# A change to a kernel

A Trainium2 kernel in raw Bass. Each change is traced through the code before it is run; then its result is given, and at the end why.

## The inputs

From the reference program:

~~~python
kernel_name = 'mk_adaln_ffn_d2_seqx_r4_a8d78d'
~~~

The reference program's inputs, by name, type and shape:

~~~text
x: float32 [8, 512, 256]
itok_B_0_3: int32 [8]
itok_B_0_8: int32 [8]
L0_cond_lora_A: float32 [4, 16, 256]
L0_cond_lora_B: float32 [4, 256, 16]
L0_cond_lang_embed: float32 [4, 256]
L0_ffn_clip_x: float32 [1]
L0_ffn_clip_down: float32 [1]
L0_ffn_w_gate: float32 [704, 256]
L0_ffn_w_up: float32 [704, 256]
L0_ffn_w_down: float32 [256, 704]
L1_cond_W1: float32 [10, 256, 64]
L1_cond_b1: float32 [10, 64]
L1_cond_W2: float32 [10, 64, 256]
L1_cond_b2: float32 [10, 256]
L1_cond_gamma: float32 [10, 256]
L1_cond_beta: float32 [10, 256]
L1_ffn_Wr: float32 [256, 9]
L1_ffn_Wg: float32 [9, 256, 704]
L1_ffn_Wu: float32 [9, 256, 704]
L1_ffn_Wd: float32 [9, 704, 256]
~~~

## The kernel

This version passes the check below. Parts that the changes do not touch are left out, as marked.

~~~python
from contextlib import ExitStack
import concourse.bass as bass
from concourse import mybir
P = 128
T = 4096
H = 256
I = 704
NB = 8
E = 9
REG = T + P
TILES = T * 2 // P + E - 1
DUMMY = E * REG
ROWS = DUMMY + P
PAY = 260
EW = 4 * I + 6 * H
MAGIC = 12582912.0
ALU = mybir.AluOpType
ACT = mybir.ActivationFunctionType
F32 = mybir.dt.float32
BF16 = mybir.dt.bfloat16
I32 = mybir.dt.int32
F16 = mybir.dt.float16
AX = mybir.AxisListType.X
AXY = mybir.AxisListType.XY
RMAX = bass.bass_isa.ReduceOp.max
CW = [P] * 5 + [I - 5 * P]
PW = [2 * I, 2 * I, 6 * H]
EXPO = 0x7F800000
SLOT = 6 * H
class Queues:
    def __init__(self, nc, ctx):
        self.nc, self.ctx = nc, ctx
        self.lists = {k: [] for k in ("pe", "act", "dve", "pool", "sp")}
        self.sems, self.count = {}, {}
        self.seen = {k: {} for k in self.lists}
    def wait(self, eng, marks):
        for name, value in marks:
            if self.seen[eng].get(name, 0) < value:
                self.seen[eng][name] = value
                s = self.sems[name]
                self.lists[eng].append(lambda e, s=s, v=value: e.wait_ge(s, v))
    def put(self, eng, name, waits, build, by=1):
        self.wait(eng, [w for w in waits if w is not None])
        if name is None:
            self.lists[eng].append(build)
            return None
        if name not in self.sems:
            self.sems[name] = self.ctx.enter_context(self.nc.semaphore("s_" + name))
            self.count[name] = 0
        self.count[name] += by
        s = self.sems[name]
        self.lists[eng].append(lambda e: build(e).then_inc(s, by))
        return (name, self.count[name])
    def dma(self, eng, name, waits, build):
        return self.put(eng, name, waits, build, 16)
def build_program(nc, x, xT, id0, id1, loraA, loraB, emb, clips, wg, wu, wd, W1, b1, W2, b2, gam, bet,
                  Wr, Wg, Wu, Wd, out):
    ctx = ExitStack()
    with ctx:
        q = Queues(nc, ctx)
        put, dma = q.put, q.dma
        Ws = nc.dram_tensor("halves", (E, P, EW), F32, kind="Internal").ap()
        Xs = nc.dram_tensor("rows", (ROWS, PAY), F32, kind="Internal").ap()
        big = ctx.enter_context(nc.sbuf_tensor("big", [P, E * EW], F32))
        small = ctx.enter_context(nc.sbuf_tensor("small", [P, 14000], F32))
        ps = ctx.enter_context(nc.psum_tensor("ps", [P, 8, 512], F32))
# ... lines 67 to 69 left out
        def carve(base, at, shape, dt=F32):
            n = 1
            for s in shape:
                n *= s
            words = n if dt not in (BF16, F16) else (n + 1) // 2
            v = base[:, at[0]:at[0] + words]
            at[0] += words
            if dt != F32:
                v = v.bitcast(dt)
            if dt in (BF16, F16):
                v = v[:, 0:n]
            if len(shape) == 2:
                v = v.rearrange("p (a b) -> p a b", a=shape[0])
            if len(shape) == 3:
                v = v.rearrange("p (a b c) -> p a b c", a=shape[0], b=shape[1])
            return v
        a = [0]
        ident = carve(small, a, [P])
        onesf = carve(small, a, [P])
        identb = carve(small, a, [P], BF16)
        tri = carve(small, a, [P], BF16)
        onesb = carve(small, a, [P], BF16)
        D4 = carve(small, a, [4, E])
        RB = carve(small, a, [E])
        base = carve(small, a, [E])
        mhalf = carve(small, a, [2])
        pcol = carve(small, a, [1])
        io72 = carve(small, a, [TILES])
        offI = carve(small, a, [TILES], I32)
        rowI = carve(small, a, [TILES], I32)
        rowF = carve(small, a, [TILES])
        slotF = carve(small, a, [TILES])
        ids = carve(small, a, [16], I32)
        cl = carve(small, a, [2])
        sig = carve(small, a, [2])
        sc = carve(small, a, [16])
        swg = carve(small, a, [3, 6])
        rwg = carve(small, a, [3, 6])
        cs = carve(small, a, [2, 6])
        mx = carve(small, a, [NB])
        hmx = carve(small, a, [NB])
        SD = carve(small, a, [H])
        wdT = carve(small, a, [6, H], BF16)
# ... lines 113 to 121 left out
        AT = carve(small, a, [NB, 32])
        BT = carve(small, a, [NB, H])
        embS = carve(small, a, [NB, 2])
        tT = carve(small, a, [2, 512])
        xq = carve(small, a, [2, 1024], BF16)
# ... lines 127 to 130 left out
        dg = carve(small, a, [P])
        assert a[0] <= 14000, a
        a = [common]
        W1S = carve(small, a, [3, P])
# ... lines 135 to 139 left out
        hq = carve(big, a7, [2, 6, 256], BF16)
        x1 = carve(big, a7, [3, 512])
# ... lines 142 to 161 left out
        pk = carve(small, a, [8])
        OH = carve(small, a, [2, 36], BF16)
# ... lines 164 to 166 left out
        GE = carve(small, a, [TILES, E])
        GA = carve(small, a, [TILES, E])
# ... lines 169 to 171 left out
        U = [carve(small, a, [TILES]) for _ in range(3)]
# ... lines 173 to 195 left out
        k0 = put("pool", "const", [], lambda e: e.memset(ident, 0.0))
# ... lines 197 to 200 left out
        k0 = put("pool", "const", [], lambda e: e.memset(padT, 0.0))
# ... lines 202 to 215 left out
        k0 = put("pool", "const", [k0], lambda e: e.iota(padT[:, 259:260].bitcast(I32), [[0, 1]], base=T,
                 channel_multiplier=1))
# ... lines 218 to 221 left out
        kedge = put("dve", "edge", [], lambda e: e.memset(stu[64:128, 5, :], 1.0))
        pieces = [(e_, j) for e_ in (4, 5, 6, 7, 8, 0, 1, 2, 3) for j in range(3)]
        EARLY = 12
        hl, stored = {}, {}
        def slot_in(n):
            o = n * SLOT if n < EARLY else 8 * 3072 + ((n - EARLY) % 3) * SLOT
            return bigf[:, o:o + PW[pieces[n][1]]]
        def col(v, n):
            c = 3 * pieces[n][0] + pieces[n][1]
            return v[:, c:c + 1]
        def halves_out(n):
# ... lines 233 to 240 left out
            return hi.bitcast(F16), lo.bitcast(F16)
        def half_load(n, waits):
            e_, j = pieces[n]
            v, nm = slot_in(n), f"hl{n if n < EARLY else n % 6}"
            if j < 2:
                hl["in", n] = dma("sp", nm, waits, lambda e: e.dma_start(v, (Wg, Wu)[j][e_]))
            else:
                v3 = v.rearrange("p (c n) -> p c n", c=6)
                dma("sp", nm, waits, lambda e: e.dma_start(v3[:, 0:5, :], Wd[e_, 0:640].rearrange("(c p) n -> p c n", p=P)))
                for r in range(2):
                    hl["in", n] = dma("sp", nm, [], lambda e, r=r: e.dma_start(v3[64 * r:64 * r + 64, 5, :], Wd[e_, 640:704]))
        def half_sum(n, waits, dve=False):
            v = slot_in(n)
            w = PW[pieces[n][1]]
# ... lines 255 to 259 left out
            else:
                m = put("act", "hsum", [hl["in", n], hl.get(("junk",)), *waits], lambda e: e.activation(
                    junk, v, ACT.Abs, accum_out=col(wsum, n)))
                hl["junk",] = m
            m = put("pool", "htop", [m], lambda e: e.partition_all_reduce(col(wtop, n), col(wsum, n), P, RMAX))
            hl["top", n] = m
        def pow2(name, waits, top, un, scl):
            m = put("dve", name, waits, lambda e: e.tensor_scalar(un.bitcast(I32), top.bitcast(I32), EXPO, None, ALU.bitwise_and))
            m = put("dve", name, [m], lambda e: e.tensor_scalar(un, un, 2.0 ** -100, 2.0 ** -14, ALU.max, ALU.mult))
            return put("dve", name, [m], lambda e: e.reciprocal(scl, un))
        def half_scale(n):
            hl["sc", n] = pow2("hsc", [hl["top", n]], col(wtop, n), col(wun, n), col(wsc, n))
        def half_hi(n, waits=()):
            hl["hi", n] = put("act", "hhi", [hl["sc", n], stored.get(n - 4), *waits], lambda e: e.activation(
                halves_out(n)[0], slot_in(n), ACT.Copy, scale=col(wsc, n)))
        def half_lo(n):
            e_, j = pieces[n]
            w = PW[j]
            hi, lo = halves_out(n)
            hl["lo", n] = m = put("dve", "hlo", [hl["hi", n]], lambda e: e.scalar_tensor_tensor(
                lo, slot_in(n), col(wsc, n), hi, ALU.mult, ALU.subtract))
            if j == 2:
                hl["lo", n] = m = put("dve", "hlo", [m], lambda e: e.tensor_copy(lo[64:128, 5 * H:6 * H], hi[64:128, 5 * H:6 * H]))
            if n >= EARLY:
                return
            o = (EARLY + n % 4) * SLOT
            ov = bigf[:, o:o + w].rearrange("p (a n) -> p a n", a=2)
            dv = Ws[e_].rearrange("p (a n) -> p a n", a=2)[:, :, j * I:j * I + w // 2]
            stored[n] = dma("sp", f"hst{n % 4}", [m], lambda e: e.dma_start(dv, ov))
        dma("sp", "ids", [], lambda e: e.dma_start(ids[0:1, 0:8], id0))
        lid = dma("sp", "ids", [], lambda e: e.dma_start(ids[0:1, 8:16], id1))
        def load_w(name, dst, src):
            dma("sp", name, [], lambda e: e.dma_start(dst[:, 0:5, :], src[0:640].rearrange("(c p) h -> p c h", p=P)))
            return dma("sp", name, [], lambda e: e.dma_start(dst[0:64, 5, :], src[640:704]))
# ... lines 294 to 296 left out
        def load_x(b, waits):
            lx.append(dma("sp", f"xin{b % 2}", waits, lambda e: e.dma_start(
                xin[:, b % 2], xT[:, :, 512 * b:512 * b + 512].rearrange("c p n -> p c n"))))
        lora = []
        def load_lora(b):
            def three(e):
                v = e.value_load(ids[0:1, b:b + 1], min_val=0, max_val=3)
                s = q.sems[f"lora{b}"]
                e.dma_start(AT[:, b:b + 1, :], loraA[bass.ds(v, 1)].rearrange("a p k -> p a k")).then_inc(s, 16)
                e.dma_start(BT[0:16, b:b + 1, :], loraB[bass.ds(v, 1)].rearrange("a r d -> r a d")).then_inc(s, 16)
                return e.dma_start(embS[:, b:b + 1, :], emb[bass.ds(v, 1)].rearrange("a p k -> p a k"))
            q.sems[f"lora{b}"] = ctx.enter_context(nc.semaphore(f"s_lora{b}"))
# ... lines 309 to 349 left out
        ev = {}
        turned = {}
        kq = {}
        def quant(j):
            st, landed = ((stg, lg), (stu, lu), (std, ld))[j]
            kq[j] = quant_w(j, st, (6, 6, 2)[j], qd if j == 2 else qg, landed, turned.get(j - 1))
# ... lines 356 to 388 left out
        kmx = expand(0)
        stages = [[], [], []]
        order = iter(range(EARLY))
        kd = None
        for i in range(2, NB + 1):
            stages = [[n for _, n in zip(range(1 if i == 2 else 2), order)], stages[0], stages[1]]
            summed, scaled, split = stages
            if i < NB:
                project(i)
            for n in (2 * i - 2, 2 * i - 1):
                if n < EARLY:
                    half_load(n, [])
            for n in scaled:
                half_scale(n)
            for n in split:
                half_lo(n)
            if i == 3:
                quant(2)
            for n in scaled[0:1]:
                half_hi(n)
            kmx = expand(i - 1)
            for n in scaled[1:]:
                half_hi(n)
            for k, n in enumerate(summed):
                half_sum(n, [kq[1]], k == 1)
            if i <= 3:
                turn(i - 1)
            if i == NB:
                lwr = dma("sp", "wr", [], lambda e: e.dma_start(WrS, Wr))
                lpad = dma("sp", "pad", [k0], lambda e: e.dma_start(out[T:T + P, :], padT[:, 0:H]))
                lpad = dma("sp", "pad", [k0], lambda e: e.dma_start(Xs[DUMMY:DUMMY + P, :], padT))
        ev = ev[2]
        for k in range(2):
            kd = put("dve", "dg", [kq[2], kid, kd], lambda e, k=k: e.tensor_scalar(dg, ident, swg[:, 2, k:k + 1], None, ALU.mult))
            kd = put("pe", "dgp", [kd, ev], lambda e, k=k: e.matmul(ps[:, 6, P * k:P * k + P], onesf, dg, start=True, stop=True))
        ksd = put("dve", "dg", [kd], lambda e: e.tensor_copy(SD, ps[:, 6, 0:H]))
        ksig = put("act", "sig", [lcl], lambda e: e.activation(sig, cl, ACT.Sigmoid))
        def scale(col, parts, mark, n):
            m = put("dve", "sc", [mark], lambda e: e.tensor_reduce(sc[:, col:col + 1], parts, AX, ALU.max))
            m = put("pool", "par", [m], lambda e: e.partition_all_reduce(sc[:, col + 1:col + 2], sc[:, col:col + 1], P, RMAX))
            m = put("dve", "sc", [m, ksig], lambda e: e.tensor_scalar(sc[:, col:col + 1], sc[:, col + 1:col + 2],
                                                                    sig[:, n:n + 1], 1.0 / 127.0, ALU.mult, ALU.mult))
            return put("dve", "sc", [m], lambda e: e.reciprocal(sc[:, col + 1:col + 2], sc[:, col:col + 1]))
        kx = scale(0, mx, kmx, 0)
        for j in range(2):
            kcs = put("dve", "cs", [kx], lambda e, j=j: e.tensor_scalar(cs[:, j, :], swg[:, j, :], sc[:, 0:1], None, ALU.mult))
        S = 16
        first_done = [pc[NB - 1], tdone[NB - 1], cdone[NB - 1]]
        tk = {}
        def mk(kind, s):
            return tk[kind, s] if s >= 0 else None
        def load_l1(b):
            def params(e):
                v = e.value_load(ids[0:1, 8 + b:9 + b], min_val=0, max_val=9)
                r, s_ = b % 3, q.sems[f"par{b % 3}"]
                e.dma_start(W1S[:, r:r + 1, :], W1[bass.ds(v, 1)].rearrange("a p k -> p a k")).then_inc(s_, 16)
                e.dma_start(b1S[0:64, r:r + 1, :], b1[bass.ds(v, 1)].rearrange("a p k -> p a k")).then_inc(s_, 16)
                e.dma_start(W2S[0:64, r:r + 1, :], W2[bass.ds(v, 1)].rearrange("a p k -> p a k")).then_inc(s_, 16)
                e.dma_start(W2S[64:65, r, :], b2[bass.ds(v, 1)]).then_inc(s_, 16)
                e.dma_start(gS[:, r, :], gam[bass.ds(v, 1)].partition_broadcast(P)).then_inc(s_, 16)
                return e.dma_start(bS[:, r, :], bet[bass.ds(v, 1)].partition_broadcast(P))
            name = f"par{b % 3}"
            if name not in q.sems:
                q.sems[name] = ctx.enter_context(nc.semaphore("s_" + name))
                q.count[name] = 0
            q.count[name] += 80
            tk["par", b] = dma("sp", name, [*(first_done if b < 3 else []), mk("beta", 2 * b - 5)], params)
        def load_xk(s):
            tk["xk", s] = dma("sp", f"xk{s % 2}", [*(first_done if s < 2 else []), mk("x1", s - 2)], lambda e: e.dma_start(
                xk[:, s % 2, :].rearrange("p (t n) -> p t n", t=2),
                x[256 * s:256 * s + 256, :].rearrange("(t p) n -> p t n", p=P)))
# ... lines 460 to 462 left out
        for s in range(2):
            load_xk(s)
        xqd, gu_use = {}, {}
        sil, prod, freeu = {}, {}, {}
        def quant_x(b):
            m = put("act", "xm", [kx, cdone[b]], lambda e: e.activation(cT[:, b, :], cT[:, b, :], ACT.Copy, bias=MAGIC,
                                                                       scale=sc[:, 1:2]))
            m = put("dve", "xq", [m, gu_use.get(b - 2)], lambda e: e.tensor_scalar(
                xq[:, b % 2, :], cT[:, b, :], MAGIC + 127.0, MAGIC, ALU.min, ALU.subtract))
            xqd[b] = put("dve", "xq", [m], lambda e: e.tensor_scalar(xq[:, b % 2, :], xq[:, b % 2, :], -128.0, None,
                                                                     ALU.max))
        quant_x(0)
        for n in stages[0]:
            half_scale(n)
        for n in stages[1]:
            half_lo(n)
        for n in stages[0]:
            half_hi(n)
        for n in stages[0]:
            half_lo(n)
        halved = [[hl["lo", 2 * b], hl["lo", 2 * b + 1]] if b < 6 else [stored[2 * b - 4], stored[2 * b - 3]] for b in range(NB)]
        n = 0
        for b in range(NB):
            for c in range(6):
                w, s = P, n % 4
                first = [kz, cdone[NB - 1], ev, ksd, tdone[NB - 1], xqd[b]]
                for j, wT in enumerate((wgT, wuT)):
                    for k in range(2):
                        m = put("pe", "gu", [*first, (sil if j == 0 else freeu).get(n - 4)],
                                lambda e, j=j, k=k, wT=wT, w=w, s=s, b=b, c=c: e.matmul(
                                    ps[0:w, 4 * j + s, :], wT[:, k, P * c:P * c + w],
                                    xq[:, b % 2, 512 * k:512 * k + 512], start=(k == 0), stop=(k == 1)))
                gu_use[b] = m
                sil[n] = put("act", "sil", [m, kcs, prod.get(n - 4)], lambda e, w=w, s=s, c=c: e.activation(
                    sgb[0:w, s, :], ps[0:w, s, :], ACT.Silu, scale=cs[0:w, 0, c:c + 1]))
                if c in (0, 2, 4):
                    freeu[n] = k = put("act", "ub", [m, kcs, prod.get(n - 4)], lambda e, s=s, c=c, n_=n // 2: e.activation(
                        ub[:, n_ % 2, :], ps[:, 4 + s, :], ACT.Copy, scale=cs[:, 1, c:c + 1]))
                    prod[n] = put("pool", "prodp", [k, sil[n], *halved[b]], lambda e, s=s, c=c, b=b, n_=n // 2: e.tensor_tensor(
                        hB[:, b, c, :], ub[:, n_ % 2, :], sgb[:, s, :], ALU.mult))
                    pooled = prod[n]
                else:
                    freeu[n] = prod[n] = put("dve", "prod", [sil[n], m, kedge, *halved[b]], lambda e, w=w, s=s, c=c, b=b: e.scalar_tensor_tensor(
                        hB[0:w, b, c, :], ps[0:w, 4 + s, :], cs[0:w, 1, c:c + 1], sgb[0:w, s, :], ALU.mult, ALU.mult))
                n += 1
                if c == 1 and b + 1 < NB:
                    quant_x(b + 1)
            khm = put("dve", "hmx", [prod[n - 1], pooled], lambda e, b=b: e.tensor_reduce(hmx[:, b:b + 1], hB[:, b], AXY, ALU.max,
                                                                                 apply_absolute_value=True))
        kh = scale(2, hmx, khm, 1)
        ksd = put("dve", "dg", [kh, ksd], lambda e: e.tensor_scalar(SD, SD, sc[:, 2:3], None, ALU.mult))
        l0 = [kh, gu_use[NB - 1], sil[n - 1]]
        wload = []
        def load_expert(e_, a, z, waits):
            at_ = pieces.index((e_, 0))
            wload.append(dma("sp", f"ew{len(wload)}", [*waits, *(stored[at_ + j] for j in range(3))],
                             lambda e: e.dma_start(bigf[:, e_ * EW + a:e_ * EW + z], Ws[e_][:, a:z])))
        def zone_free(n):
            e_, j = pieces[n]
            return None if e_ == 8 else mk("hq", 2 * ((e_ * EW + EW // 2 + j * I + PW[j] // 2 - 1) // 3072) + 1)
        def st_hy(s):
            v = hB[:, s // 2, :, 256 * (s % 2):256 * (s % 2) + 256]
            tk["hy", s] = put("act", "hy", [kh], lambda e: e.activation(v, v, ACT.Copy, bias=MAGIC, scale=sc[:, 3:4]))
        def st_hq(s):
            v = hB[:, s // 2, :, 256 * (s % 2):256 * (s % 2) + 256]
            m = put("dve", "hq", [mk("hy", s), mk("pd", s - 2), *l0], lambda e: e.tensor_scalar(
                hq[:, s % 2], v, MAGIC + 127.0, MAGIC, ALU.min, ALU.subtract))
            tk["hq", s] = put("dve", "hq", [m], lambda e: e.tensor_scalar(
                hq[:, s % 2], hq[:, s % 2], -128.0, None, ALU.max))
        def st_down(s):
            for t in range(2):
                for c in range(6):
                    w = CW[c]
                    tk["pd", s] = put("pe", "pd", [*l0, mk("hq", s), mk("x1", s - 2)], lambda e, t=t, c=c, w=w: e.matmul(
                        ps[:, s % 2, 256 * t:256 * t + 256], hq[0:w, s % 2, c, P * t:P * t + P], wdT[0:w, c, :],
                        start=(c == 0), stop=(c == 5)))
        def st_x1(s):
            v = x1[:, s % 3, :]
            m = put("dve", "x1", [mk("pd", s), ksd, mk("y", s - 3), mk("xst", s - 3)], lambda e: e.tensor_tensor(
                v.rearrange("p (t n) -> p t n", t=2), ps[:, s % 2, :].rearrange("p (t n) -> p t n", t=2),
                SD.rearrange("p (a n) -> p a n", a=1).to_broadcast([P, 2, H]), ALU.mult))
            tk["x1", s] = put("dve", "x1", [m, mk("xk", s)], lambda e: e.tensor_tensor(v, v, xk[:, s % 2, :], ALU.add))
        def st_xst(s):
            v = x1[:, s % 3, :]
            tk["xst", s] = dma("sp", f"xst{s % 3}", [tk["x1", s]], lambda e: e.dma_start(
                out[256 * s:256 * s + 256, :].rearrange("(t p) n -> p t n", p=P), v.rearrange("p (t n) -> p t n", t=2)))
        def st_px(s):
            for t in range(2):
                for k in range(2):
                    m = put("pe", "px", [tk["x1", s], mk("x1T", s - 1)], lambda e, t=t, k=k: e.transpose(
                        ps[:, 2, 256 * k + P * t:256 * k + P * t + P], x1[:, s % 3, 256 * t + P * k:256 * t + P * k + P], ident))
            tk["px", s] = m
        def st_x1T(s):
            tk["x1T", s] = put("act", "x1T", [mk("px", s), mk("hd", s - 2)], lambda e: e.activation(x1T[:, s % 2, :], ps[:, 2, :], ACT.Copy))
        def st_hd(s):
            b = s // 2
            for k in range(2):
                tk["hd", s] = put("pe", "hd", [mk("x1T", s), mk("par", b), mk("relu", s - 1)], lambda e, k=k: e.matmul(
                    ps[0:64, 3, 0:256], W1S[:, b % 3, 64 * k:64 * k + 64], x1T[:, s % 2, 256 * k:256 * k + 256],
                    start=(k == 0), stop=(k == 1)))
        def st_relu(s):
            b = s // 2
            tk["relu", s] = put("act", "relu", [tk["hd", s], mk("par", b), mk("ad", s - 2)], lambda e: e.activation(
                hT1[0:64, s % 2, :], ps[0:64, 3, 0:256], ACT.Relu, bias=b1S[0:64, b % 3, :]))
        def st_ad(s):
            b = s // 2
            for t in range(2):
                tk["ad", s] = put("pe", "ad", [tk["relu", s], kone, mk("par", b), mk("y", s - 1)], lambda e, t=t: e.matmul(
                    ps[:, 4, 256 * t:256 * t + 256], hT1[0:65, s % 2, P * t:P * t + P], W2S[0:65, b % 3, :],
                    start=True, stop=True))
        def st_ln(s):
            r = s % 2
            tk["y", s] = put("dve", "y", [tk["ad", s], mk("gam", s - 2)], lambda e: e.tensor_tensor(
                yb[:, r, :], ps[:, 4, :], x1[:, s % 3, :], ALU.add))
            for t in range(2):
                m = put("dve", "bn", [tk["y", s]], lambda e, t=t: e.bn_stats(st6[:, r, t, :], yb[:, r, 256 * t:256 * t + 256]))
# ... lines 579 to 581 left out
            m = put("dve", "bn", [], lambda e: e.tensor_scalar(vpe[:, r, :], mv[:, r, :, 1], 1e-5, None, ALU.add))
            m = put("pool", "rstd", [m, mk("nrm", s - 2)], lambda e: e.tensor_tensor(
                rstd[:, r, :], vpe[:, r, :], mhalf, ALU.pow))
            tk["rstd", s] = put("pool", "rstd", [m], lambda e: e.tensor_tensor(
                nb[:, r, :], nm[:, r, :], rstd[:, r, :], ALU.mult))
        def st_nrm(s):
            r = s % 2
            for t in range(2):
                tk["nrm", s] = put("act", "nrm", [mk("rstd", s)], lambda e, t=t: e.activation(
                    yb[:, r, 256 * t:256 * t + 256], yb[:, r, 256 * t:256 * t + 256], ACT.Identity,
                    bias=nb[:, r, t:t + 1], scale=rstd[:, r, t:t + 1]))
        def st_aff(s):
            b, r = s // 2, s % 2
            pv = pay[b % 3][:, 2 * r:2 * r + 2, :]
            y3 = yb[:, r, :].rearrange("p (t n) -> p t n", t=2)
            g3 = gS[:, b % 3:b % 3 + 1, :].to_broadcast([P, 2, H])
            b3 = bS[:, b % 3:b % 3 + 1, :].to_broadcast([P, 2, H])
            tk["gam", s] = m = put("pool", "gam", [tk["nrm", s], mk("par", b), mk("sc", b - 3)], lambda e: e.tensor_tensor(
                pv[:, :, 0:H], y3, g3, ALU.mult))
            put("pool", "gam", [], lambda e: e.iota(pv[:, :, 259:260].bitcast(I32), [[P, 2], [0, 1]], base=256 * s,
                                                    channel_multiplier=1))
            tk["beta", s] = put("pool", "gam", [m], lambda e: e.tensor_tensor(pv[:, :, 0:H], pv[:, :, 0:H], b3, ALU.add))
        def st_pl(s):
            b, r = s // 2, s % 2
            pv = pay[b % 3][:, 2 * r:2 * r + 2, :]
            for t in range(2):
                for k in range(2):
                    m = put("pe", "pl", [tk["beta", s], mk("lnT", s - 1)], lambda e, t=t, k=k: e.transpose(
                        ps[:, 5, 256 * k + P * t:256 * k + P * t + P], pv[:, t, P * k:P * k + P], ident))
            tk["pl", s] = m
        def st_lnT(s):
            tk["lnT", s] = put("act", "lnT", [mk("pl", s), mk("lg", s - 2)], lambda e: e.activation(lnT[:, s % 2, :], ps[:, 5, :], ACT.Copy))
        def st_logit(s):
            b, r = s // 2, s % 2
            for t in range(2):
                o = 16 * (2 * r + t)
                for k in range(2):
                    tk["lg", s] = put("pe", "lg", [tk["lnT", s], lwr, mk("L", b - 1)], lambda e, t=t, k=k, o=o: e.matmul(
                        ps[:, 6, o:o + E], lnT[:, r, 256 * k + P * t:256 * k + P * t + P], WrS[:, k, :],
                        start=(k == 0), stop=(k == 1)))
        def bc(v):
            return v.rearrange("p (t a) -> p t a", a=1).to_broadcast([P, 4, E])
        def tt(name, waits, o, i0, i1, op):
            return put("dve", name, waits, lambda e: e.tensor_tensor(o, i0, i1, op))
        def red(name, waits, o, i0, op):
            return put("dve", name, waits, lambda e: e.tensor_reduce(o, i0, AX, op))
        oh1, oh2 = [ohF[:, 36 * k:36 * k + 36].rearrange("p (t n) -> p t n", t=4) for k in range(2)]
        dl, ex = [v[:, 0:36].rearrange("p (t n) -> p t n", t=4) for v in (dlF, exF)]
        posIf = [v.rearrange("p k t -> p (k t)") for v in posI]
        def st_L(b):
            lv = ps[:, 6, 0:64].rearrange("p (t n) -> p t n", t=4)[:, :, 0:E]
            tk["L", b] = put("dve", "rt", [tk["lg", 2 * b + 1], mk("route", b - 1), mk("ex", b - 1)], lambda e:
                             e.tensor_copy(Lg, lv))
        def st_route(b):
            m = tk["L", b]
            m = mm = red("rt", [m], m1, Lg, ALU.max)
            tt("rt", [m], dl, Lg, bc(m1), ALU.subtract)
            m = tt("rt", [], Eq, Lg, bc(m1), ALU.is_equal)
            m = tt("rt", [m], Eq, Eq, D4, ALU.mult)
            m = red("rt", [m], k1, Eq, ALU.max)
            m = tt("rt", [m], oh1, D4, bc(k1), ALU.is_equal)
            m = put("dve", "rt", [m], lambda e: e.scalar_tensor_tensor(L2, oh1, -3.0e38, Lg, ALU.mult, ALU.add))
            m = red("rt", [m], m2, L2, ALU.max)
            md = tt("rt", [m], dlF[:, 36:40], m2, m1, ALU.subtract)
            tk["ex", b] = put("act", "ex", [md], lambda e: e.activation(exF, dlF, ACT.Exp))
            m = tt("rt", [m], Eq, L2, bc(m2), ALU.is_equal)
            m = tt("rt", [m], Eq, Eq, D4, ALU.mult)
            m = red("rt", [m], k2, Eq, ALU.max)
            mo2 = tt("rt", [m], oh2, D4, bc(k2), ALU.is_equal)
            o3 = OH[:, b % 2, :].rearrange("p (t n) -> p t n", t=4)
            tk["oh", b] = tt("rt", [mo2, mk("rk", b - 2)], o3, oh1, oh2, ALU.add)
        def st_rank(b):
            oh = OH[:, b % 2, :]
            for t in range(5):
                o = 9 * t if t < 4 else 64
                for u in range(min(t + 1, 4)):
                    tk["rk", b] = put("pe", "rk", [tk["oh", b], mk("pos", b - 1)], lambda e, t=t, u=u, o=o: e.matmul(
                        ps[:, 7, o:o + 9], tri if u == t else onesb, oh[:, 9 * u:9 * u + 9],
                        start=(u == 0), stop=(u == min(t, 3))))
        def st_route2(b):
            pv = pay[b % 3]
            mb = tt("rt", [tk["rk", b], k0, mk("route", b - 1)], pos, ps[:, 7, 0:36].rearrange("p (t n) -> p t n", t=4),
                    base.rearrange("p (a n) -> p a n", a=1).to_broadcast([P, 4, E]), ALU.add)
            tk["pos", b] = tt("rt", [mb], base, ps[:, 7, 64:73], base, ALU.add)
            mz = red("rt", [tk["ex", b]], Z, ex, ALU.add)
            m4 = tt("rt", [mb], poh.rearrange("p (k t n) -> p k t n", k=2, t=4), ohF.rearrange("p (k t n) -> p k t n", k=2, t=4),
                    pos.rearrange("p (a t) n -> p a t n", a=1).to_broadcast([P, 2, 4, E]), ALU.mult)
            mz = put("dve", "rt", [mz], lambda e: e.reciprocal(pp[:, 0:4], Z))
            m4 = red("rt", [m4], pk, poh.rearrange("p (a n) -> p a n", n=E), ALU.add)
            mz = tt("rt", [mz], pp[:, 4:8], exF[:, 36:40], pp[:, 0:4], ALU.mult)
            put("dve", "rt", [m4, mk("sc", b - 3)], lambda e: e.tensor_copy(posIf[b % 3], pk))
            mz = tt("rt", [mz], ws, pp[:, 0:4], pp[:, 4:8], ALU.add)
            put("dve", "rt", [], lambda e: e.tensor_copy(pv[:, :, 258], pk[:, 0:4]))
            mz = put("dve", "rt", [mz], lambda e: e.reciprocal(rws, ws))
            tk["route", b] = tt("rt", [mz], pv[:, :, 256:258].rearrange("p t k -> p k t"),
                                pp.rearrange("p (k t) -> p k t", k=2),
                                rws.rearrange("p (a t) -> p a t", a=1).to_broadcast([P, 2, 4]), ALU.mult)
        def st_scatter(b, half):
            for t in range(2 * half, 2 * half + 2):
                for k in range(2):
                    tk["sc", b] = dma("pool", f"sc{b % 3}", [tk["route", b], tk["beta", 2 * b + 1]], lambda e, t=t, k=k:
                        e.indirect_dma_start(out=Xs[:, :], out_offset=bass.IndirectOffsetOnAxis(
                            ap=posI[b % 3][:, k, t:t + 1], axis=0), in_=pay[b % 3][:, t, :], in_offset=None))
        for i in range(S + 8):
            def at(lag, f):
                if 0 <= i - lag < S:
                    f(i - lag)
            def piece(lag, f, *more):
                if 0 <= i - lag < 27 - EARLY:
                    f(EARLY + i - lag, *more)
            rb, odd = divmod(i - 6, 2)
            sb, half = divmod(i - 8, 2)
            at(4, st_aff)
            at(1, st_hq)
            at(2, st_x1)
            if not odd and 0 <= rb < NB:
                st_L(rb)
            at(3, st_ln)
            piece(1, half_sum, [])
            at(0, st_hy)
            at(1, st_down)
            at(2, st_px)
            at(2, st_x1T)
            at(2, st_hd)
            at(4, st_pl)
            at(2, st_relu)
            at(4, st_lnT)
            piece(3, half_lo)
            piece(2, half_scale)
            at(3, st_nrm)
            if 0 <= i - 2 < 27 - EARLY:
                half_hi(EARLY + i - 2, [zone_free(EARLY + i - 2)])
            at(2, st_ad)
            at(4, st_logit)
            if 0 <= rb < NB:
                (st_route2 if odd else st_route)(rb)
                if not odd:
                    st_rank(rb)
            if 0 <= sb < NB - 1:
                st_scatter(sb, half)
            if odd and rb == NB - 1:
                st_scatter(rb, 0)
                st_scatter(rb, 1)
            if 2 <= i < S:
                load_xk(i)
            at(2, st_xst)
            piece(0, half_load, [hl.get(("hi", EARLY + i - 3)), hl.get(("lo", EARLY + i - 3)), *l0, ev, xqd[NB - 1]])
            if i == S - 1:
                load_expert(4, 0, 4096, [mk("hq", 13)])
            if i == S:
                load_expert(4, 4096, EW, [mk("hq", S - 1)])
            if i == S + 1:
                load_expert(5, 0, EW, [mk("hq", S - 1), hl["lo", 26]])
            if i == S + 2:
                load_expert(6, 0, EW, [hl["lo", 26]])
            if i == S + 3:
                load_expert(7, 0, EW, [tk["y", S - 1], tk["xst", S - 1], tk["pd", S - 1], tk["x1", S - 1]])
            b = (i - 5) // 2 + 3
            if i >= 5 and i % 2 == 1 and 3 <= b < NB:
                load_l1(b)
        last = NB - 1
        cond_done = [tk["route", last], tk["lg", S - 1], tk["rk", last], tk["ex", last], tk["lnT", S - 1],
                     tk["beta", S - 1], tk["ad", S - 1]]
        cnt, nt, cum, A9, one9, tmp = tt9
        e72, r72, _ = t72
        m = tt("tb", cond_done, cnt, base, RB, ALU.subtract)
        mI = put("dve", "tb", [], lambda e: e.tensor_copy(baseI, base))
        m1_ = put("dve", "tb", [], lambda e: e.memset(one9, 1.0))
        m = put("dve", "tb", [m], lambda e: e.tensor_scalar(tmp, cnt, 1.0 / 128, 127.0 / 256, ALU.mult, ALU.add))
        m = put("dve", "tb", [m], lambda e: e.tensor_scalar(nt, tmp, MAGIC, MAGIC, ALU.add, ALU.subtract))
        ma = put("dve", "tb", [m], lambda e: e.tensor_scalar(A9, nt, -128.0, float(REG), ALU.mult, ALU.add))
        m = put("dve", "tb", [m, m1_], lambda e: e.tensor_tensor_scan(cum, one9, nt, 0.0, ALU.mult, ALU.add))
        c72 = cum.rearrange("p (a n) -> p a n", a=1).to_broadcast([P, TILES, E])
# ... lines 755 to 757 left out
        mr = tt("tb", [m], GA, GE, a72, ALU.mult)
        me = red("tb", [m], e72, GE, ALU.add)
        mr = red("tb", [mr], r72, GA, ALU.add)
        me = put("dve", "tb", [me], lambda e: e.tensor_scalar(e72, e72, float(E - 1), float(2 * EW), ALU.min, ALU.mult))
        me = put("dve", "tb", [me], lambda e: e.tensor_copy(offI, e72))
        mr = put("dve", "tb", [mr], lambda e: e.scalar_tensor_tensor(r72, io72, 128.0, r72, ALU.mult, ALU.add))
        mr = put("dve", "tb", [mr], lambda e: e.tensor_scalar(rowF, r72, float(DUMMY), None, ALU.min))
        ms = put("dve", "tb", [mr], lambda e: e.tensor_scalar(slotF, rowF, pcol, None, ALU.add))
        tab = put("dve", "tb", [mr], lambda e: e.tensor_copy(rowI, rowF))
        for e_ in range(E):
            def padded(e, e_=e_):
                v = e.value_load(baseI[0:1, e_:e_ + 1], min_val=0, max_val=DUMMY - P)
                return e.dma_start(Xs[bass.ds(v, P), :], padT)
            lpad = dma("sp", "pad", [mI], padded)
        mg = me
        put("dve", "tu", [me], lambda e: e.tensor_scalar(GA[:, :, 0:1], GE[:, :, 0:1], -1.0, 1.0, ALU.mult, ALU.add))
        mg = tt("tu", [], GA[:, :, 1:E], GE[:, :, 0:E - 1], GE[:, :, 1:E], ALU.subtract)
        mg = put("dve", "tu", [mg], lambda e: e.tensor_copy(GA[:, :, E - 1], GE[:, :, E - 2]))
        w3 = wun.rearrange("p (n j) -> p j n", j=3)
        for j in range(3):
            mg = tt("tu", [mg], GE, GA, w3[:, j:j + 1, :].to_broadcast([P, TILES, E]), ALU.mult)
            mg = red("tu", [mg], U[j], GE, ALU.add)
        rows_ready = [lpad, tk["sc", last], tk["sc", last - 1], tk["sc", last - 2]]
        out_ready = [lpad] + [mk("xst", s) for s in range(S - 3, S)]
        kidh = put("dve", "identh", rows_ready, lambda e: e.tensor_copy(identh, ident))
        def load_rows(t):
            def rows(e):
                v = e.value_load(rowI[0:1, t:t + 1], min_val=0, max_val=DUMMY)
                return e.dma_start(xs[t % 9], Xs[bass.ds(v, P), :])
            tk["xs", t] = dma("sp", f"xs{t % 9}", [tab, *rows_ready, mk("add", t - 9)], rows)
        def x_bound(t):
            tk["xa", t] = put("act", "xa", [mk("xs", t), mk("xp", t - 3), mk("xc", t - 6)], lambda e: e.activation(
                xh[t % 3][:, 0, :], xs[t % 9][:, 0:H], ACT.Abs, accum_out=xc[t % 6][:, 0:1]))
        def x_scale(t):
            c = xc[t % 6]
            tk["xsc", t] = pow2("xsc", [mk("xa", t), mk("sg", t - 6), mk("hid", t - 6)], c[:, 0:1], c[:, 1:2], c[:, 2:3])
            put("dve", "xc", [tk["xsc", t], mg], lambda e: e.tensor_scalar(c[:, 3:4], c[:, 1:2], U[0][:, t:t + 1], None, ALU.mult))
            tk["xc", t] = put("dve", "xc", [], lambda e: e.tensor_scalar(c[:, 4:5], c[:, 1:2], U[1][:, t:t + 1], None, ALU.mult))
        def x_hi(t):
            tk["xhi", t] = put("act", "xhi", [mk("xsc", t)], lambda e: e.activation(
                xh[t % 3][:, 0, :], xs[t % 9][:, 0:H], ACT.Copy, scale=xc[t % 6][:, 2:3]))
        def x_lo(t):
            tk["xlo", t] = put("dve", "xlo", [mk("xhi", t), mk("xp", t - 3)], lambda e: e.scalar_tensor_tensor(
                xh[t % 3][:, 1, :], xs[t % 9][:, 0:H], xc[t % 6][:, 2:3], xh[t % 3][:, 0, :], ALU.mult, ALU.subtract))
        psx = ps[:, 6, :].bitcast(F16)
        psh = psf[:, 2048:3072].bitcast(F16)
        def turn_rows(t):
            for k in range(4):
                tk["xp", t] = put("pe", "xp", [mk("xlo", t), mk("xhi", t), kidh, mk("xsT", t - 1)], lambda e, k=k: e.transpose(
                    psx[:, P * k:P * k + P], xh[t % 3][:, k // 2, P * (k % 2):P * (k % 2) + P], identh))
        def evac_rows(t):
            tk["xsT", t] = put("dve", "xsT", [mk("xp", t), mk("up", t - 2)], lambda e: e.tensor_copy(
                xsT[t % 2], psx[:, 0:4 * P].rearrange("p (k n) -> p k n", k=4)))
        off = {}
        def proj(t, j, free):
            def first(e):
                off[t] = e.value_load(offI[0:1, t:t + 1], min_val=0, max_val=(E - 1) * 2 * EW)
            if j == 0:
                put("pe", None, [tab], first)
            for h in range(2):
                for n, (k, xp, wp) in enumerate([(k, *c) for k in range(2) for c in ((0, 0), (0, 1), (1, 0))]):
                    m = put("pe", ("gate", "up")[j], [tk["xsT", t], free, *wload, hl["hi", 26], hl["lo", 26]], lambda e, h=h, k=k, xp=xp, wp=wp, n=n: e.matmul(
                        ps[:, 2 * j + h, 0:352], xsT[t % 2][:, 2 * xp + k, :],
                        bigh[:, bass.ds(off[t] + wp * EW + (2 * j + k) * I + 352 * h, 352)], start=(n == 0), stop=(n == 5)))
            tk[("gate", "up")[j], t] = m
        def silu(t):
            tk["sg", t] = put("act", "sg", [tk["gate", t], mk("xc", t), mk("hid", t - 2)], lambda e: e.activation(
                sgE[t % 2].rearrange("p (a n) -> p a n", a=2), ps[:, 0:2, 0:352], ACT.Silu, scale=xc[t % 6][:, 3:4]))
        def times(t):
            tk["hid", t] = put("dve", "hid", [mk("sg", t), mk("up", t), mk("hhi", t - 2), mk("hlo", t - 2)],
                               lambda e: e.scalar_tensor_tensor(
                hid[t % 2].rearrange("p (a n) -> p a n", a=2), ps[:, 2:4, 0:352], xc[t % 6][:, 4:5],
                sgE[t % 2].rearrange("p (a n) -> p a n", a=2), ALU.mult, ALU.mult))
        def h_bound(t):
            tk["ha", t] = put("act", "ha", [mk("hid", t), mk("hp", t - 2), mk("yw", t - 4)], lambda e: e.activation(
                hh[t % 2][:, 0:I], hid[t % 2], ACT.Abs, accum_out=hc[t % 4][:, 0:1]))
        def h_scale(t):
            c = hc[t % 4]
            tk["hsc2", t] = pow2("hsc2", [mk("ha", t), mk("yw", t - 4)], c[:, 0:1], c[:, 1:2], c[:, 2:3])
        def h_hi(t):
            tk["hhi", t] = put("act", "hhi2", [mk("hsc2", t)], lambda e: e.activation(
                hh[t % 2][:, 0:I], hid[t % 2], ACT.Copy, scale=hc[t % 4][:, 2:3]))
        def h_lo(t):
            for o, a_, b_ in ((I, 5 * P, I), (6 * P, 0, 5 * P)):
                tk["hlo", t] = put("dve", "hlo2", [mk("hhi", t), mk("hp", t - 2)], lambda e, o=o, a_=a_, b_=b_: e.scalar_tensor_tensor(
                    hh[t % 2][:, o:o + b_ - a_], hid[t % 2][:, a_:b_], hc[t % 4][:, 2:3], hh[t % 2][:, a_:b_],
                    ALU.mult, ALU.subtract))
        def turn_hid(t):
            for c in range(11):
                tk["hp", t] = put("pe", "hp", [mk("hhi", t), mk("hlo", t), mk("hTa", t - 1), mk("hTb", t - 1)], lambda e, c=c: e.transpose(
                    psh[:, P * c:P * c + P], hh[t % 2][:, P * c:P * c + P], identh))
        def evac_hid_a(t):
            tk["hTa", t] = put("act", "hTa", [mk("hp", t), mk("dn", t - 2), mg], lambda e: e.activation(
                hTE[t % 2][:, 0:8, :], psh[:, 0:1024].rearrange("p (c n) -> p c n", c=8), ACT.Copy))
        def evac_hid_b(t):
            tk["hTb", t] = put("dve", "hTb", [mk("hp", t), mk("dn", t - 2), mg], lambda e: e.tensor_copy(
                hTE[t % 2][:, 8:11, :], psh[:, 1024:1408].rearrange("p (c n) -> p c n", c=3)))
        def down(t):
            terms = [(P, 5, 1, 5)] + [(P, *x) for c in range(5) for x in ((c, 0, c), (c, 1, c), (6 + c, 0, c))] + [(64, 5, 0, 5)]
            for n, (w, hc_, wp, c) in enumerate(terms):
                tk["dn", t] = put("pe", "dn", [mk("hTa", t), mk("hTb", t), mk("yw", t - 1)], lambda e, n=n, w=w, hc_=hc_, wp=wp, c=c: e.matmul(
                    ps[:, 7, 0:H], hTE[t % 2][0:w, hc_, :], bigh[0:w, bass.ds(off[t] + wp * EW + 4 * I + H * c, H)],
                    start=(n == 0), stop=(n == len(terms) - 1)))
# ... lines 861 to 868 left out
        def finish(t):
            tk["yw", t] = put("dve", "yw", [mk("w", t), tk["dn", t], mk("add", t - 3)], lambda e: e.tensor_scalar(
                yw[t % 3], ps[:, 7, 0:H], wt[t % 4][:, 2:3], U[2][:, t:t + 1], ALU.mult, ALU.mult))
            tk["add", t] = dma("pool", "add", [tk["yw", t], mk("add", t - 1), *out_ready], lambda e: e.indirect_dma_start(
                out=out[:, :], out_offset=bass.IndirectOffsetOnAxis(ap=xs[t % 9][:, 259:260].bitcast(I32), axis=0),
                in_=yw[t % 3], in_offset=None, compute_op=ALU.add))
# ... lines 875 to 884 left out
        for t in range(TILES + 2):
            def on(lag, f):
                if 0 <= t - lag < TILES:
                    f(t - lag)
# ... lines 889 to 908 left out
            on(-5, load_rows)
        q.wait("sp", [tk["add", TILES - 1], *out_ready])
        block = ctx.enter_context(nc.Block())
        @block.sync
        def _(e):
            for f in q.lists["sp"]:
                f(e)
        @block.tensor
        def _(e):
            for f in q.lists["pe"]:
                f(e)
        @block.scalar
        def _(e):
            for f in q.lists["act"]:
                f(e)
        @block.vector
        def _(e):
            for f in q.lists["dve"]:
                f(e)
        @block.gpsimd
        def _(e):
            for f in q.lists["pool"]:
                f(e)
def kernel(x, itok_B_0_3, itok_B_0_8, L0_cond_lora_A, L0_cond_lora_B, L0_cond_lang_embed, L0_ffn_clip_x,
# ... lines 933 to 938 left out
    def split(a, k):
        a = np.asarray(a)
        lead, n = a.shape[:-2], a.shape[-1]
        a = a.reshape(*lead, k, 128, n)
        return np.ascontiguousarray(np.swapaxes(a, -3, -2)).reshape(*lead, 128, k * n)
# ... lines 944 to 970 left out
    for name, a in ins.items():
        a = np.ascontiguousarray(a)
        arrays["in_" + name] = a
        aps[name] = nc.dram_tensor("in_" + name, a.shape, mb.dt.from_np(a.dtype), kind="ExternalInput").ap()
    out = nc.dram_tensor("out_0", (4096 + 128, 256), mb.dt.float32, kind="ExternalOutput").ap()
# ... lines 976 to 980 left out
~~~

## The check

Each version is built for the chip and then run in the instruction-level simulator with its race detector on. The run must end, and the outputs must be finite and agree with the reference within bounds. A version can fail by a data race, a semaphore race, a deadlock, NaN or inf, wrong values, a read of memory that it has not written, or a refusal by the build. The simulator fills memory that was never written with NaN and refuses most reads of bytes that still belong to an earlier tile.

## Change 1, to the kernel above

~~~diff
--- before.py
+++ after.py
@@ -94,6 +94,7 @@
         base = carve(small, a, [E])
         mhalf = carve(small, a, [2])
         pcol = carve(small, a, [1])
+        first_silu = carve(small, a, [2])
         io72 = carve(small, a, [TILES])
         offI = carve(small, a, [TILES], I32)
         rowI = carve(small, a, [TILES], I32)
@@ -423,6 +424,7 @@
             kd = put("pe", "dgp", [kd, ev], lambda e, k=k: e.matmul(ps[:, 6, P * k:P * k + P], onesf, dg, start=True, stop=True))
         ksd = put("dve", "dg", [kd], lambda e: e.tensor_copy(SD, ps[:, 6, 0:H]))
         ksig = put("act", "sig", [lcl], lambda e: e.activation(sig, cl, ACT.Sigmoid))
+        put("act", "table", [k0], lambda e: e.activation(first_silu[:, 0:1], pcol, ACT.Silu))
         def scale(col, parts, mark, n):
             m = put("dve", "sc", [mark], lambda e: e.tensor_reduce(sc[:, col:col + 1], parts, AX, ALU.max))
             m = put("pool", "par", [m], lambda e: e.partition_all_reduce(sc[:, col + 1:col + 2], sc[:, col:col + 1], P, RMAX))
@@ -437,6 +439,8 @@
         tk = {}
         def mk(kind, s):
             return tk[kind, s] if s >= 0 else None
+        def scattered_rows(b):
+            return [tk["sc", b, t] for t in range(4)] if b >= 0 else []
         def load_l1(b):
             def params(e):
                 v = e.value_load(ids[0:1, 8 + b:9 + b], min_val=0, max_val=9)
@@ -476,11 +480,8 @@
             half_scale(n)
         for n in stages[1]:
             half_lo(n)
-        for n in stages[0]:
-            half_hi(n)
-        for n in stages[0]:
-            half_lo(n)
-        halved = [[hl["lo", 2 * b], hl["lo", 2 * b + 1]] if b < 6 else [stored[2 * b - 4], stored[2 * b - 3]] for b in range(NB)]
+        def halved(b):
+            return [hl["lo", 2 * b], hl["lo", 2 * b + 1]] if b < 6 else [stored[2 * b - 4], stored[2 * b - 3]]
         n = 0
         for b in range(NB):
             for c in range(6):
@@ -498,15 +499,22 @@
                 if c in (0, 2, 4):
                     freeu[n] = k = put("act", "ub", [m, kcs, prod.get(n - 4)], lambda e, s=s, c=c, n_=n // 2: e.activation(
                         ub[:, n_ % 2, :], ps[:, 4 + s, :], ACT.Copy, scale=cs[:, 1, c:c + 1]))
-                    prod[n] = put("pool", "prodp", [k, sil[n], *halved[b]], lambda e, s=s, c=c, b=b, n_=n // 2: e.tensor_tensor(
+                    prod[n] = put("pool", "prodp", [k, sil[n], *halved(b)], lambda e, s=s, c=c, b=b, n_=n // 2: e.tensor_tensor(
                         hB[:, b, c, :], ub[:, n_ % 2, :], sgb[:, s, :], ALU.mult))
                     pooled = prod[n]
                 else:
-                    freeu[n] = prod[n] = put("dve", "prod", [sil[n], m, kedge, *halved[b]], lambda e, w=w, s=s, c=c, b=b: e.scalar_tensor_tensor(
+                    freeu[n] = prod[n] = put("dve", "prod", [sil[n], m, kedge, *halved(b)], lambda e, w=w, s=s, c=c, b=b: e.scalar_tensor_tensor(
                         hB[0:w, b, c, :], ps[0:w, 4 + s, :], cs[0:w, 1, c:c + 1], sgb[0:w, s, :], ALU.mult, ALU.mult))
                 n += 1
                 if c == 1 and b + 1 < NB:
                     quant_x(b + 1)
+                    if b + 1 >= 5:
+                        half_load(EARLY + b - 4, [xqd[b + 1]])
+                if b == 0 and c == 3:
+                    for k in stages[0]:
+                        half_hi(k)
+                    for k in stages[0]:
+                        half_lo(k)
             khm = put("dve", "hmx", [prod[n - 1], pooled], lambda e, b=b: e.tensor_reduce(hmx[:, b:b + 1], hB[:, b], AXY, ALU.max,
                                                                                  apply_absolute_value=True))
         kh = scale(2, hmx, khm, 1)
@@ -596,7 +604,7 @@
             y3 = yb[:, r, :].rearrange("p (t n) -> p t n", t=2)
             g3 = gS[:, b % 3:b % 3 + 1, :].to_broadcast([P, 2, H])
             b3 = bS[:, b % 3:b % 3 + 1, :].to_broadcast([P, 2, H])
-            tk["gam", s] = m = put("pool", "gam", [tk["nrm", s], mk("par", b), mk("sc", b - 3)], lambda e: e.tensor_tensor(
+            tk["gam", s] = m = put("pool", "gam", [tk["nrm", s], mk("par", b), *scattered_rows(b - 3)], lambda e: e.tensor_tensor(
                 pv[:, :, 0:H], y3, g3, ALU.mult))
             put("pool", "gam", [], lambda e: e.iota(pv[:, :, 259:260].bitcast(I32), [[P, 2], [0, 1]], base=256 * s,
                                                     channel_multiplier=1))
@@ -669,7 +677,7 @@
             mz = put("dve", "rt", [mz], lambda e: e.reciprocal(pp[:, 0:4], Z))
             m4 = red("rt", [m4], pk, poh.rearrange("p (a n) -> p a n", n=E), ALU.add)
             mz = tt("rt", [mz], pp[:, 4:8], exF[:, 36:40], pp[:, 0:4], ALU.mult)
-            put("dve", "rt", [m4, mk("sc", b - 3)], lambda e: e.tensor_copy(posIf[b % 3], pk))
+            put("dve", "rt", [m4, *scattered_rows(b - 3)], lambda e: e.tensor_copy(posIf[b % 3], pk))
             mz = tt("rt", [mz], ws, pp[:, 0:4], pp[:, 4:8], ALU.add)
             put("dve", "rt", [], lambda e: e.tensor_copy(pv[:, :, 258], pk[:, 0:4]))
             mz = put("dve", "rt", [mz], lambda e: e.reciprocal(rws, ws))
@@ -679,9 +687,12 @@
         def st_scatter(b, half):
             for t in range(2 * half, 2 * half + 2):
                 for k in range(2):
-                    tk["sc", b] = dma("pool", f"sc{b % 3}", [tk["route", b], tk["beta", 2 * b + 1]], lambda e, t=t, k=k:
+                    tk["sc", b, t] = dma("pool", f"sc{b % 3}{t}", [tk["route", b], tk["beta", 2 * b + 1]], lambda e, t=t, k=k:
                         e.indirect_dma_start(out=Xs[:, :], out_offset=bass.IndirectOffsetOnAxis(
                             ap=posI[b % 3][:, k, t:t + 1], axis=0), in_=pay[b % 3][:, t, :], in_offset=None))
+                scattered.append(tk["sc", b, t])
+        scattered = []
+        parts = [(e_, k) for e_ in (5, 6, 7) for k in range(3)]
         for i in range(S + 8):
             def at(lag, f):
                 if 0 <= i - lag < S:
@@ -697,8 +708,8 @@
             if not odd and 0 <= rb < NB:
                 st_L(rb)
             at(3, st_ln)
-            piece(1, half_sum, [])
             at(0, st_hy)
+            piece(0, half_sum, [])
             at(1, st_down)
             at(2, st_px)
             at(2, st_x1T)
@@ -706,11 +717,11 @@
             at(4, st_pl)
             at(2, st_relu)
             at(4, st_lnT)
-            piece(3, half_lo)
-            piece(2, half_scale)
+            piece(2, half_lo)
+            piece(1, half_scale)
             at(3, st_nrm)
-            if 0 <= i - 2 < 27 - EARLY:
-                half_hi(EARLY + i - 2, [zone_free(EARLY + i - 2)])
+            if 0 <= i - 1 < 27 - EARLY:
+                half_hi(EARLY + i - 1, [zone_free(EARLY + i - 1)])
             at(2, st_ad)
             at(4, st_logit)
             if 0 <= rb < NB:
@@ -725,23 +736,30 @@
             if 2 <= i < S:
                 load_xk(i)
             at(2, st_xst)
-            piece(0, half_load, [hl.get(("hi", EARLY + i - 3)), hl.get(("lo", EARLY + i - 3)), *l0, ev, xqd[NB - 1]])
-            if i == S - 1:
-                load_expert(4, 0, 4096, [mk("hq", 13)])
+            if EARLY + i + 1 >= EARLY + 3 and EARLY + i + 1 < 27:
+                half_load(EARLY + i + 1, [hl["hi", EARLY + i - 2], hl["lo", EARLY + i - 2]])
+            if i == 12:
+                load_expert(4, 0, 1024, [mk("hq", 11)])
+            if i == 14:
+                load_expert(4, 1024, 4096, [mk("hq", 13)])
             if i == S:
                 load_expert(4, 4096, EW, [mk("hq", S - 1)])
-            if i == S + 1:
-                load_expert(5, 0, EW, [mk("hq", S - 1), hl["lo", 26]])
-            if i == S + 2:
-                load_expert(6, 0, EW, [hl["lo", 26]])
-            if i == S + 3:
-                load_expert(7, 0, EW, [tk["y", S - 1], tk["xst", S - 1], tk["pd", S - 1], tk["x1", S - 1]])
+            while i > S and scattered and parts:
+                e_, k = parts[0]
+                if e_ == 7 and i < S + 3:
+                    break
+                parts.pop(0)
+                load_expert(e_, 1536 * k, min(1536 * k + 1536, EW), [scattered.pop(0), mk("hq", S - 1), hl["lo", 26],
+                            *([tk["y", S - 1], tk["xst", S - 1], tk["pd", S - 1], tk["x1", S - 1]] if e_ == 7 else [])])
+            scattered.clear()
             b = (i - 5) // 2 + 3
             if i >= 5 and i % 2 == 1 and 3 <= b < NB:
                 load_l1(b)
         last = NB - 1
+        assert not parts
         cond_done = [tk["route", last], tk["lg", S - 1], tk["rk", last], tk["ex", last], tk["lnT", S - 1],
                      tk["beta", S - 1], tk["ad", S - 1]]
+        put("act", "table", cond_done, lambda e: e.activation(first_silu[:, 1:2], pcol, ACT.Silu))
         cnt, nt, cum, A9, one9, tmp = tt9
         e72, r72, _ = t72
         m = tt("tb", cond_done, cnt, base, RB, ALU.subtract)
@@ -764,11 +782,12 @@
         mr = put("dve", "tb", [mr], lambda e: e.tensor_scalar(rowF, r72, float(DUMMY), None, ALU.min))
         ms = put("dve", "tb", [mr], lambda e: e.tensor_scalar(slotF, rowF, pcol, None, ALU.add))
         tab = put("dve", "tb", [mr], lambda e: e.tensor_copy(rowI, rowF))
+        lpads = [lpad]
         for e_ in range(E):
             def padded(e, e_=e_):
                 v = e.value_load(baseI[0:1, e_:e_ + 1], min_val=0, max_val=DUMMY - P)
                 return e.dma_start(Xs[bass.ds(v, P), :], padT)
-            lpad = dma("sp", "pad", [mI], padded)
+            lpads.append(dma(("sp", "act")[e_ % 2], f"pad{e_ % 2}", [mI], padded))
         mg = me
         put("dve", "tu", [me], lambda e: e.tensor_scalar(GA[:, :, 0:1], GE[:, :, 0:1], -1.0, 1.0, ALU.mult, ALU.add))
         mg = tt("tu", [], GA[:, :, 1:E], GE[:, :, 0:E - 1], GE[:, :, 1:E], ALU.subtract)
@@ -777,8 +796,9 @@
         for j in range(3):
             mg = tt("tu", [mg], GE, GA, w3[:, j:j + 1, :].to_broadcast([P, TILES, E]), ALU.mult)
             mg = red("tu", [mg], U[j], GE, ALU.add)
-        rows_ready = [lpad, tk["sc", last], tk["sc", last - 1], tk["sc", last - 2]]
-        out_ready = [lpad] + [mk("xst", s) for s in range(S - 3, S)]
+        lpads = [lpads[0], *lpads[-2:]]
+        rows_ready = [*lpads, *scattered_rows(last), *scattered_rows(last - 1), *scattered_rows(last - 2)]
+        out_ready = [*lpads] + [mk("xst", s) for s in range(S - 3, S)]
         kidh = put("dve", "identh", rows_ready, lambda e: e.tensor_copy(identh, ident))
         def load_rows(t):
             def rows(e):
~~~

### Trace

**Step 1. The hunks in order.**
- `first_silu`: 2 new words in `small`, moving later carves by 8 bytes.
- `put("act", "table", [k0], ...)`: dummy Silu of `pcol`, new semaphore `table`.
- `scattered_rows(b)`: four marks `tk["sc", b, t]`.
- `half_hi`/`half_lo` of `stages[0]` move into the gate/up loop at b=0, c=3; `halved` becomes a function.
- `half_load` of pieces 12 to 14 moves into that loop, waiting `xqd[b + 1]`.
- `st_aff`, `st_route2`: `mk("sc", b - 3)` becomes four marks.
- `st_scatter`: semaphore `sc{b%3}{t}` and list `scattered`.
- Sum, scale, hi and lo of late pieces run one trip earlier; later loads are reindexed.
- Expert loads are split and paced by scatters, with `assert not parts`.
- A second dummy Silu; pads split over `sp`/`act` with `pad0`/`pad1`; `rows_ready` and `out_ready` rebuilt.

**Step 2. Dummy Silus.** Is `pcol` written before the first? Its writer is left out; pool's `const` counter is cumulative, so `k0` covers any earlier `const` write. The output `first_silu` has no reader, and columns 0 and 1 are distinct. SBUF to SBUF is legal on ScalarE. The second waits on `cond_done`, all issued earlier. Space grows by 8 bytes under `assert a[0] <= 14000`; the total cannot be formed.

**Step 3. Moved piece 11.** The i loop takes [0], [1,2], [3,4], [5,6], [7,8], [9,10], [11], so afterwards `stages[0]` is [11] and `stages[1]` is [9,10]. Is a mark looked up too early? `halved(0)` needs lo 0 and 1; `halved(5)` lo 10 and 11; `halved(7)` stored 10 and 11; piece 11 is done at b=0. Input slot 11 is words 16896 to 18432, inside hB[5] (15360 to 18432), whose products wait lo 11. Its output is 15·1536 = 23040 to 24576, inside hB[7], whose products wait `stored[11]`. ACT's hi 11 follows sil 3 and waits sc 11 (already queued on DVE) and stored 7. DVE's lo follows product 3, which needs sil 3. No cycle. The reused name `k` is rebound before its next use, and the lambdas bind it by default.

**Step 4. Early loads 12 to 14.** b=4, 5, 6 give pieces 12, 13, 14, at words 24576, 26112 and 27648, ending at 29184. The removed waits are `l0`, `ev`, `xqd[7]`. What else lives there? The carve of `cT` is left out. If its eight 1024-word blocks begin at 24576, slot 12 covers blocks 0 to 1, slot 13 blocks 1 to 2, slot 14 blocks 3 to 4. The waits are xqd 5, 6 and 7, each past the blocks covered. `xqd[5]` also implies `gu_use[3]`, hence `ev`, `kz` and `ksd`, which every gu waits on. hB ends at 24576. Whether `wgT`, `sgb` or `ub` lie in the zone is not printed, so nothing shows a conflict.

Semaphores: 12 reuses `hl0`; piece 0's increment was awaited before its products, long before `xqd[5]`. SP holds `stored[11]` before this load, so b=7 products are not blocked by it.

**Step 5. Shifted pipeline.** At trip i: sum of 12+i, hi and scale of 11+i, lo of 10+i, load of 13+i from i=2. At i=0, sum 12 follows `st_hy(0)`, so ACT has passed `kh`. At i=1, hi 12 writes expert 8's area after `kh`, as required for anything of the gate phase there. At i=2, load 15 enters slot 0 awaiting hi 12 (trip 1) and lo 12 (this trip, earlier). Sum 12 precedes hi 12 through top and scale, so all readers of slot 0 are covered. Last load: i=13, piece 26, used by sum 26 at i=14, hi 26 at i=15, lo 26 at i=16.

Is `zone_free` defined one trip earlier? hq s is queued at i=s+1. Piece 15 at i=4 needs hq 1 (i=2). Piece 16 at i=5 needs 3583//3072=1, hq 3 (i=4). Piece 18 at i=7: 7231//3072=2, hq 5 (i=6). Piece 21 at i=10: 11583//3072=3, hq 7. Piece 24 at i=13: 15935//3072=5, hq 11 (i=12). Piece 26: 17407//3072=5. All exist.

Can it hang? ACT's sum at i waits a load queued at i-1, which waits hi of i-2 and lo of i-1. DVE's scale waits htop of i-1. SP's earlier items wait x1, beta i-4 and hq already queued. No wait points at a later item.

**Step 6. Scatter semaphores.** Each `sc{b%3}{t}` gets two DMAs, 32 per block: `sc12` reads 32, 64, 96 for b=1, 4, 7. The Trainium skill's DMA page says only the full count means landed; the mark is the full pair. Can b+3 fill the count of b? Block b+3's scatter waits its `beta`, whose pool predecessor `gam` waits all four rows of b, so no. Marks exist in time: aff for block b first runs at i=2b+4, scatter half 1 of b-3 at 2b+3. `rows_ready` takes blocks 5, 6, 7, which cover all twelve cumulative counters.

**Step 7. Expert loads.** Expert 4 starts at 17408: 0 to 1024 ends at 18432 (hB[5], hq 11 queued at i=12); to 4096 ends at 21504 (hB[6], hq 13 at i=14); the rest is hB[7], hq 15 at i=16. Experts 5 and 6 span 21760 to 30464 and wait hq 15 and lo 26, so staging slots are free. Expert 7 keeps the y, xst, pd and x1 waits, with y 15 queued at i=18.

Do `parts` empty? Two scatters at i=17 give (5,0),(5,1); i=18 (5,2),(6,0); i=19 (6,1),(6,2); i=20 (7,0),(7,1); i=21 has six entries and takes (7,2). The assertion holds. The column ends 1536, 3072, 4352 cover EW. SP waits for scatters, but by i=17 its x and parameter loads and the last `xst` are already queued, so scatters cannot depend on anything behind.

**Step 8. Pads.** e_ even goes to SP on `pad0`, odd to ACT on `pad1`. The last two marks are e_=7 and e_=8, each the final value of its counter; `lpads[0]` keeps the earlier pad writes. ACT waits `mI` before `value_load`, and DVE's `tb` work needs only earlier ACT items. HWDGE on ACT is allowed by the skill's DMA page. Do pads from two queues overlap? Each starts at RB plus count within a REG = T+128 region, so 128 rows stay inside it and beyond scattered rows. `padT` is only read.

**Step 9. Weighing.** No printed line yields a race, hang or missing key. The riskiest new access is the early `half_load(EARLY + b - 4, [xqd[b + 1]])`, closed for `cT` by that wait under the layout assumed; the unprinted carve, and `pcol`'s writer, leave some risk of a data race. The forecast is that the version passes.

Verdict before the run: it passes the check (chance of passing: 77 in 100).

### Result

The version passed the check.

## Why change 1 passed

A near version failed with a semaphore race:

~~~text
SemaphoreRace: SP (I-620) waits for semaphore $194 s_sc1 >= 224, which can be met by Pool (I-26591) (incremented it to 144), Pool (I-26594) (incremented it to 160), Pool (I-26597) (incremented it to 176), Pool (I-26600) (incremented it to 192), Pool (I-26612) (incremented it to 208), Pool (I-26615) (incremented it to 224) and also by Pool (I-26597) (incremented it to 176), Pool (I-26600) (incremented it to 192), Pool (I-26612) (incremented it to 208), Pool (I-26615) (incremented it to 224), Pool (I-26618) (incremented it to 240), Pool (I-26621) (incremented it to 256): on hardware the wait may pass after either.
~~~

From that version to this one:

~~~diff
--- before.py
+++ after.py
@@ -440,4 +440,6 @@
         def mk(kind, s):
             return tk[kind, s] if s >= 0 else None
+        def scattered_rows(b):
+            return [tk["sc", b, t] for t in range(4)] if b >= 0 else []
         def load_l1(b):
             def params(e):
@@ -603,5 +605,5 @@
             g3 = gS[:, b % 3:b % 3 + 1, :].to_broadcast([P, 2, H])
             b3 = bS[:, b % 3:b % 3 + 1, :].to_broadcast([P, 2, H])
-            tk["gam", s] = m = put("pool", "gam", [tk["nrm", s], mk("par", b), mk("sc", b - 3)], lambda e: e.tensor_tensor(
+            tk["gam", s] = m = put("pool", "gam", [tk["nrm", s], mk("par", b), *scattered_rows(b - 3)], lambda e: e.tensor_tensor(
                 pv[:, :, 0:H], y3, g3, ALU.mult))
             put("pool", "gam", [], lambda e: e.iota(pv[:, :, 259:260].bitcast(I32), [[P, 2], [0, 1]], base=256 * s,
@@ -676,5 +678,5 @@
             m4 = red("rt", [m4], pk, poh.rearrange("p (a n) -> p a n", n=E), ALU.add)
             mz = tt("rt", [mz], pp[:, 4:8], exF[:, 36:40], pp[:, 0:4], ALU.mult)
-            put("dve", "rt", [m4, mk("sc", b - 3)], lambda e: e.tensor_copy(posIf[b % 3], pk))
+            put("dve", "rt", [m4, *scattered_rows(b - 3)], lambda e: e.tensor_copy(posIf[b % 3], pk))
             mz = tt("rt", [mz], ws, pp[:, 0:4], pp[:, 4:8], ALU.add)
             put("dve", "rt", [], lambda e: e.tensor_copy(pv[:, :, 258], pk[:, 0:4]))
@@ -686,8 +688,8 @@
             for t in range(2 * half, 2 * half + 2):
                 for k in range(2):
-                    tk["sc", b] = dma("pool", f"sc{b % 3}", [tk["route", b], tk["beta", 2 * b + 1]], lambda e, t=t, k=k:
+                    tk["sc", b, t] = dma("pool", f"sc{b % 3}{t}", [tk["route", b], tk["beta", 2 * b + 1]], lambda e, t=t, k=k:
                         e.indirect_dma_start(out=Xs[:, :], out_offset=bass.IndirectOffsetOnAxis(
                             ap=posI[b % 3][:, k, t:t + 1], axis=0), in_=pay[b % 3][:, t, :], in_offset=None))
-                scattered.append(tk["sc", b])
+                scattered.append(tk["sc", b, t])
         scattered = []
         parts = [(e_, k) for e_ in (5, 6, 7) for k in range(3)]
@@ -795,5 +797,6 @@
             mg = tt("tu", [mg], GE, GA, w3[:, j:j + 1, :].to_broadcast([P, TILES, E]), ALU.mult)
             mg = red("tu", [mg], U[j], GE, ALU.add)
-        rows_ready = [*lpads, tk["sc", last], tk["sc", last - 1], tk["sc", last - 2]]
+        lpads = [lpads[0], *lpads[-2:]]
+        rows_ready = [*lpads, *scattered_rows(last), *scattered_rows(last - 1), *scattered_rows(last - 2)]
         out_ready = [*lpads] + [mk("xst", s) for s in range(S - 3, S)]
         kidh = put("dve", "identh", rows_ready, lambda e: e.tensor_copy(identh, ident))
~~~

The riskiest place is pacing expert loads by scatters still in flight. At i=17, `st_scatter(4, 1)` appends the marks of t=2 and t=3, and `load_expert` for (5, 0) waits the first.

In the near version all eight scatters of a block share `f"sc{b % 3}"`. Block 1 leaves `sc1` at 128; block 4's eight DMAs take it from 144 to 256. The t=2 mark is 224, six DMAs. The message shows `s_sc1 >= 224` met either by the increments to 144 through 224 or by those to 176 through 256: t=3's pair can stand in for t=0's. The Trainium skill's DMA page gives the rule: DMAs in flight on one semaphore can fill each other's count.

Here `f"sc{b % 3}{t}"` gives each pair its own counter: `sc12` reads 32, 64, 96, and SP waits 64. Only block 7 could add more, and its scatters wait `beta`, behind a `gam` that waits `*scattered_rows(b - 3)`. `rows_ready` then needs all twelve counters. The starting kernel kept one semaphore per value of `b % 3` safely, because its waits took only whole-block marks.

`lpads = [lpads[0], *lpads[-2:]]` likewise leaves, beside the earlier `pad` mark, only the final `pad0` and `pad1` counts; its absence alone was not run.

On a chip. No chip run of this version is shown, and a pass in the simulator leaves that open.

The trace in hindsight. The forecast was right. Step 6 decided it: separate counters, whole-pair marks, and block b+3 held behind block b. It did not spell out that the partial wait through `scattered` is the new danger.

Step 4 is false in "The removed waits are `l0`, `ev`, `xqd[7]`": piece 14 still waits `xqd[7]`, since b=6 passes `xqd[b + 1]`, and the removed list also held hi and lo of pieces 9, 10 and 11.

Step 4 assumed where `cT` lies, and step 2 rested on the unprinted writer of `pcol`. The pass shows no conflict from either in the simulator, but does not confirm the assumed layout.

To carry over. When a change starts waiting on a partial count of a semaphore shared by several DMAs in flight, check whether a later DMA's increments can replace an earlier one's; give each awaited group its own counter and order its reuse behind that group or behind the wait.
